# A change to a kernel

A Trainium2 kernel in raw Bass. Each change is traced through the code before it is run; then its result is given, and at the end why.

## The inputs

From the reference program:

~~~python
kernel_name = 'mk_gnn_resnorm_d2_gnn_r8_345a8e'
~~~

The reference program's inputs, by name, type and shape:

~~~text
x: float32 [12500, 256]
src: int32 [212500]
dst: int32 [212500]
edge_attr_16: float32 [212500, 16]
edge_weight: float32 [212500]
L0_gnn_W1: float32 [256, 256]
L0_gnn_b1: float32 [256]
L0_gnn_W2: float32 [256, 256]
L0_gnn_b2: float32 [256]
L0_gnn_gamma: float32 [256]
L0_gnn_beta: float32 [256]
L0_gnn_eps_gin: float32 []
L1_gnn_weight: float32 [256, 256]
~~~

## The kernel

This version passes the check below. Parts that the changes do not touch are left out, as marked.

~~~python
from contextlib import ExitStack
import numpy as np
import concourse.bass as bass
from concourse import mybir
P = 128
D = 256
KH = D // P
WIDE = D + 16
PAIR = 2 * P
RING = 32
HALF = RING // 2
AHEAD = HALF // 2
TWO = 2
# ... lines 14 to 17 left out
BW = 2
SUPER = 18
COLS = 2 * SUPER
THIRDS = 3
SPAN = COLS // THIRDS
PARTS = 6
HEADS = 4
WIDTH = COLS // PARTS
BATCH = 8
TILE_ONES = BATCH + TWO
ALONE = 2 * TWO + BATCH
# ... lines 29 to 45 left out
def gnn(nc, x, src, dst, edge_weight, w1, b1, w2, b2, gamma, beta, eps_gin, w3, lists, stage_dram, z_dram, x1_dram, out):
    f32, i32, bf16 = mybir.dt.float32, mybir.dt.int32, mybir.dt.bfloat16
# ... lines 48 to 50 left out
    ds = bass.ds
    N, E = x.shape[0], src.shape[0]
    NT = -(-N // P)
    LAST = N - (NT - 1) * P
    NP, ROUNDS, PADP, NB = edge_sizes(E)
    ROWS = NB * P
    NBK, SPARE, ENTRIES = list_sizes(N, E)
    NB1 = NBK + 1
# ... lines 59 to 62 left out
    BUCKET = BW * P
    assert NT == NBK * BW and NS * SUPER <= ROWS and NBK + COLS * P // SLOTS <= P and 2 * NS + 4 == NT and (-(-CHUNKS // (2 * RING)) + 1) * RING <= ROWS + RING
    assert RING == 32 and BATCH == 8 and NT % 2 == 0 and GROUP * XBUFS <= RING
# ... lines 66 to 68 left out
    WORK = COLS * NBK // 2 + COLS * NBK // 4 + 2 * PARTS * WIDTH * P
    ZEROS = ENTRIES // (P * P)
    LG = NT - (NG - 1) * GROUP
    assert BUCKET * GROUP * P == 1 << 17 and EARLY % 2 == 0 and EARLY < NG - 3
    assert NG % 2 == 1 and NG > XBUFS and LG == 2 and (N - (NG - 1) * GROUP * P) % LG == 0
    ctx = ExitStack()
    with ctx:
        def sb(name, shape, dt):
            return ctx.enter_context(nc.sbuf_tensor(name, shape, dt))
        def sem(name):
            return ctx.enter_context(nc.semaphore(name))
        x_pair = sb("x_pair", [P, 2, 2, D], f32)
        z_pair = sb("z_pair", [P, 2, KH, 2 * P], f32)
        ring_rows = sb("ring", [P, RING, 2, WIDE], f32)
        ring = ring_rows[:, :, :, 0:D]
        summands = ring_rows[:, :, :, 0:D + 1]
        ring_self = ring_rows[:, :, :, D]
        srcT = sb("srcT", [P, ROWS + RING, 2], i32)
        dstT = sb("dstT", [P, ROWS, 2], f32)
        wT = sb("wT", [P, ROWS, 2], f32)
        selfT = sb("selfT", [P, ROWS, 2], f32)
# ... lines 90 to 102 left out
        bucket_i = sb("bucket_i", [P, COLS], i32)
        local_i = sb("local_i", [P, COLS], i32)
        pad = sb("pad", [P, COLS], f32)
        bucket_f = sb("bucket_f", [P, COLS], f32)
        row_total = sb("row_total", [P, THIRDS, NB1], bf16)
        within = sb("within", [P, COLS], f32)
        key = sb("key", [P, COLS], f32)
        runs_i = sb("runs_i", [P, NB1], i32)
        runs_to = sb("runs_to", [P, NB1], f32)
        run_at = sb("run_at", [P, NB1], f32)
        first_slot = sb("first_slot", [P, NB1], f32)
        many = sb("many", [P, NB1], f32)
        place_f = sb("place_f", [P, COLS], f32)
        place_i = sb("place_i", [P, COLS], i32)
        parts_i = sb("parts_i", [P, 2, COLS], i32)
# ... lines 118 to 120 left out
        ranks_f = sb("ranks_f", [P, THIRDS + 1, NB1], f32)
        slot_is = sb("slot_is", [P, 2, WIDTH, SLOTS], f32)
        filled = sb("filled", [P, NB1], f32)
        shifted = sb("shifted", [P, NB1 + 1], f32)
        jump = sb("jump", [P, NB1], f32)
        chosen = sb("chosen", [P, NB1], f32)
        taken = sb("taken", [P, NB1], f32)
        target_f = sb("target_f", [P, NS], f32)
        run_bucket = sb("run_bucket", [P, NS], f32)
        run_begin = sb("run_begin", [P, NS], f32)
        begin_row = sb("begin_row", [P, NB1], f32)
        region_i = sb("region_i", [P, NB1], i32)
        run_offset = sb("run_offset", [P, 1], f32)
        target = sb("target", [P, NS], i32)
        packed = sb("packed", [P, 2, 2 * SLOTS], f32)
        chunk_at = sb("chunk_at", [P, BLOCKS], f32)
# ... lines 137 to 149 stand in the diff
        idx = sb("idx", [P, RING, 2], i32)
        ident = sb("ident", [P, P], f32)
        self_term = sb("self_term", [P, P], f32)
        iota_f = sb("iota_f", [P, BUCKET], f32)
        part_i = sb("part_i", [P, 1], i32)
        part_f = sb("part_f", [P, 1], f32)
        iota_i = work[:, 0:BUCKET].bitcast(i32)
        limit_i = work[:, BUCKET:BUCKET + NT + 1].bitcast(i32)
        col_i = work[:, 2000:2000 + SPAN * SPAN].bitcast(i32).rearrange("p (a b) -> p a b", a=SPAN)
        limit = work[:, 3400:3400 + NT + 1]
        sweep_i = work[0:1, 3600:3600 + NT + 1].bitcast(i32)
        sweep_f = work[0:1, 3800:3800 + NT + 1]
        below = work[:, 512:512 + NB * 2 * NT].rearrange("p (b a t) -> p b a t", a=2, t=NT)
        ones = sb("ones", [P, 1], f32)
        zeros = sb("zeros", [1, 2 * D], bf16)
        unsorted_p = sb("unsorted_p", [P, 1], f32)
        row = work[0:1, 4000:4000 + 12 * (NT + 1)].rearrange("p (a t) -> p a t", a=12)
        row_i = work[0:1, 5200:5200 + 3 * NT].bitcast(i32).rearrange("p (a t) -> p a t", a=3)
        flag = sb("flag", [1, 3], f32)
        table = sb("table", [1, NT, 10], mybir.dt.uint16)
        sweeps = sb("sweeps", [1, 1], i32)
        w1s = sb("w1s", [P, KH, D], f32)
        w2s = sb("w2s", [P, KH, D], f32)
        w3s = work[:, 8704:8704 + KH * D].rearrange("p (k n) -> p k n", k=KH)
        cols = sb("cols", [P, 4, KH], f32)
# ... lines 175 to 177 left out
        agg = sb("agg", [P, 2, D], f32)
        aggT = sb("aggT", [P, KH, 2 * P], f32)
        hidT = sb("hidT", [P, KH, 2 * P], f32)
        zstats = sb("zstats", [P, KH, DUOS, 6], f32)
        zmv = sb("zmv", [P, KH, 2], f32)
        zsd = sb("zsd", [P, KH], f32)
        zrstd = sb("zrstd", [P, KH], f32)
        scale = sb("scale", [P, KH], f32)
        shift = sb("shift", [P, KH], f32)
        ring_flat = ring_rows[:, :, :, :].rearrange("p a c d -> p (a c d)")
        z_group = ring_flat[:, 0:XBUFS * GROUP * D].rearrange("p (g m f n) -> p g m f n", g=XBUFS, m=GROUP // 2, f=KH)
        x_group = ring_flat[:, XBUFS * GROUP * D:2 * XBUFS * GROUP * D].rearrange("p (g t d) -> p g t d", g=XBUFS, t=GROUP)
        zn = ones_flat[:, 0:2 * GROUP * D].rearrange("p (b f n) -> p b f n", b=2, f=KH)
# ... lines 191 to 195 left out
        ps = ctx.enter_context(nc.psum_tensor("ps", [P, 8, 512], f32))
        acc = [ps[:, b, 0:D] for b in range(2)]
        acc_wide = [ps[:, b, 0:D + 1] for b in range(2)]
# ... lines 199 to 202 left out
        p_rank = ps[:, 0, D + 1:D + 1 + (THIRDS + 1) * NB1].rearrange("p (q j) -> p q j", j=NB1)
# ... lines 204 to 210 left out
        bucket_nodes = flat[:, 0:BUCKET]
        p_base = flat[:, rest:rest + THIRDS * NB1].rearrange("p (q j) -> p q j", j=NB1)
        rest += THIRDS * NB1
        p_packed = flat[:, rest:rest + 2 * COLS].rearrange("p (f c) -> p f c", f=2)
        assert rest + 2 * COLS <= 1024
        p_counts = ps[0:1, 5, 0:2 * NT]
        p_unsorted = ps[:, 6, 0:1]
        member = work[:, 0:COLS * NBK // 2].bitcast(bf16).rearrange("p (c j) -> p c j", j=NBK)
        half_sum = work[:, COLS * NBK // 2:COLS * NBK // 2 + COLS * NBK // 4].bitcast(bf16).rearrange("p (q c j) -> p q c j", q=THIRDS, j=NBK)
        at_of_run = COLS * NBK // 2 + COLS * NBK // 4
        at_values = at_of_run + PARTS * WIDTH * P
        of_run = work[:, at_of_run:at_values].rearrange("p (b c n) -> p b c n", b=PARTS, n=P)
        values = work[:, at_values:at_values + PARTS * WIDTH * P].rearrange("p (b c n f) -> p b c n f", b=PARTS, n=SLOTS, f=2)
        assert at_values + PARTS * WIDTH * P == WORK and NS * 2 * SLOTS <= WORK
        all_runs = work[:, 0:NS * 2 * SLOTS].rearrange("p (s n) -> p s n", s=NS)
        rows2 = work[:, 0:BLOCKS * 2 * P].rearrange("p (b n f) -> p b n f", n=P, f=2)
        ring_f = ring_rows[:, :, :, :].rearrange("p a c d -> p (a c d)")
        assert BLOCKS * 2 * P <= NS * 2 * SLOTS and NS * 2 * SLOTS + 4 * P <= 8704 and RING * 2 <= 4 * P and LG <= 2
        EARLY_CHUNKS = 2 * RING
        p_keys = ps[:, 0, D:D + P]
        p_most = ps[0:1, 0, D + P:D + 2 * P]
        most = sb("most", [P, 1], f32)
        most_i = sb("most_i", [1, STEPS], i32)
        normed_by = sb("normed_by", [1, STEPS], mybir.dt.uint16)
        key_i = work[:, NS * 2 * SLOTS:NS * 2 * SLOTS + 4 * P].bitcast(i32)
        idx2 = srcT[:, :, :].rearrange("p r c -> p (r c)")
        into2 = dstT[:, :, :].rearrange("p r c -> p (r c)")
        w2T = wT[:, :, :].rearrange("p r c -> p (r c)")
        acc2 = [ps[:, b, :] for b in range(2)]
# ... lines 240 to 250 stand in the diff
        sumT = work[:, BW * D:2 * BW * D].rearrange("p (t k n) -> p t k n", t=BW, k=KH)
        one_list = NB * PAIR
        as_list = lambda of, at: of[:, at:at + one_list].rearrange("p (b e) -> p b e", b=NB)
        src_i = as_list(ring_f, HALF * 2 * WIDE).bitcast(i32)
        src_f = as_list(ring_f, HALF * 2 * WIDE + one_list)
        dst_i = as_list(ones_flat, 0).bitcast(i32)
        next_i = as_list(ones_flat, one_list).bitcast(i32)
        down_f = as_list(ones_flat, 2 * one_list)
        dst_f = as_list(work, NS * 2 * SLOTS)
        w_f = as_list(work, NS * 2 * SLOTS + one_list)
        assert NS * 2 * SLOTS + 2 * one_list <= WORK
# ... lines 262 to 274 left out
        s_setup = sem("s_setup")
# ... lines 276 to 331 left out
        s_chunks = sem("s_chunks")
# ... lines 333 to 345 left out
        s_landed2 = sem("s_landed2")
        s_onehot2 = sem("s_onehot2")
        s_added2 = sem("s_added2")
# ... lines 349 to 360 left out
        s_vn = sem("s_vn")
        s_y = sem("s_y")
        s_out = sem("s_out")
        s_passed = {e.engine: sem(f"s_passed_{n}") for n, e in (("dve", nc.vector), ("sp", nc.sync), ("pool", nc.gpsimd), ("act", nc.scalar), ("pe", nc.tensor))}
        block = ctx.enter_context(nc.Block())
        def entry(eng, j, columns):
            _, values = nc.values_load_multi_w_load_instructions(
# ... lines 368 to 376 stand in the diff
        FIRST_SLOT = XBUFS - (NG - XBUFS) % XBUFS
        def slot_of(g):
            return (g + FIRST_SLOT) & (XBUFS - 1)
        def x_tile(g, t):
            return x_group[:, ds(slot_of(g), 1), t, :].rearrange("p a d -> p (a d)")
# ... lines 382 to 388 stand in the diff
        def _(sp):
            def edges(to, of, count, at, s):
                rows, rest = divmod(count, PAIR)
                full = rows // P
                n = 0
                if full:
                    sp.dma_start(to[:, 0:full, :], of[at:at + full * P * PAIR].rearrange("(b p e) -> p b e", p=P, e=PAIR)).then_inc(s, 16)
                    n += 1
                if rows % P:
                    sp.dma_start(to[0:rows % P, full, :], of[at + full * P * PAIR:at + rows * PAIR].rearrange("(p e) -> p e", e=PAIR)).then_inc(s, 16)
                    n += 1
                if rest:
                    sp.dma_start(to[rows % P:rows % P + 1, rows // P, 0:rest], of[at + rows * PAIR:at + count].rearrange("(p e) -> p e", p=1)).then_inc(s, 16)
# ... lines 402 to 419 left out
            for t in range(0, NT, GROUP):
                n = min(GROUP, NT - t)
                sp.dma_start(x1_dram[t * P:(t + n) * P, :].rearrange("(t p) d -> p t d", p=P),
                             zero_row[:, :].unsqueeze(1).to_broadcast([P, n, D])).then_inc(s_x1_zero, 16)
            sp.wait_ge(s_table, 1)
            n_sweeps = sp.value_load(sweeps[0:1, 0:1], min_val=1, max_val=NT)
# ... lines 426 to 478 left out
            rounds2 = sp.value_load(rounds_i[0:1, 0:1], min_val=2, max_val=-(-CHUNKS // (2 * RING)))
            pairs2 = sp.value_load(rounds_i[0:1, 1:2], min_val=0, max_val=CHUNKS // 2)
            def load_idx2(row, h):
                sp.dma_start(idx[:, h * HALF:(h + 1) * HALF, :], srcT[:, ds(row + h * HALF, HALF), :]).then_inc(s_idx2[h], 16)
            def landed2(r, g):
                with sp.If(r * RING + g * TWO < pairs2):
                    sp.wait_ge(s_row2[g], r * (32 * TWO) + 32 * TWO)
                    sp.sem_inc(s_landed2, TWO)
# ... lines 487 to 501 left out
        def _(pool):
# ... lines 503 to 506 left out
            nc.gpsimd.memset(srcT[:, ROWS:ROWS + RING, :], 0).then_inc(s_fill, 1)
            nc.gpsimd.iota(part_i[:, :], pattern=[[0, 1]], base=0, channel_multiplier=1).then_inc(s_iota, 1)
            nc.gpsimd.iota(iota_i, pattern=[[1, BUCKET]], base=0, channel_multiplier=0).then_inc(s_iota, 1)
# ... lines 510 to 564 left out
            pool.wait_ge(s_chunks, 1)
# ... lines 566 to 581 left out
            _, normed = nc.values_load_multi_w_load_instructions(
# ... lines 583 to 599 left out
            with pool.Fori(1, rounds2) as r:
                for h in range(2):
                    pool.wait_ge(s_idx2[h], r * 16)
                    stand(pool)
                    for q in range(h * HALF, (h + 1) * HALF, TWO):
                        with pool.If(r * RING + q < pairs2):
                            pool.wait_ge(s_added2, r * RING + q + 2)
# ... lines 607 to 609 left out
        def _(dve):
            done = [0]
            def setup(ins):
                done[0] += 1
                ins.then_inc(s_setup, 1)
            def sync():
                dve.wait_ge(s_setup, done[0])
# ... lines 617 to 636 left out
            nc.vector.memset(zeros[:, :], 0.0).then_inc(s_const, 1)
# ... lines 638 to 649 left out
            lo, end, slo, send, new, tmp, rep, off = (row[0:1, k, 0:NT] for k in range(8))
# ... lines 651 to 719 left out
            def members(k):
# ... lines 721 to 724 left out
                nc.vector.tensor_scalar(bucket_i[:, :], src_k, 8, None, ALU.arith_shift_right).then_inc(s_sort, 1)
                nc.vector.tensor_scalar(local_i[:, :], src_k, BUCKET - 1, None, ALU.bitwise_and).then_inc(s_sort, 1)
                nc.vector.tensor_scalar(pad[:, :], dst_k, float(BIG), None, ALU.is_ge).then_inc(s_sort, 1)
# ... lines 728 to 758 left out
            def places(k, fore):
# ... lines 760 to 768 left out
                nc.vector.tensor_scalar(runs_i[:, :], total, float(SLOTS - 1), None, ALU.add).then_inc(s_sort, 1)
                after(k, n0 + 2)
                nc.vector.tensor_scalar(runs_i[:, :], runs_i[:, :], 6, None, ALU.arith_shift_right).then_inc(s_sort, 1)
                after(k, n0 + 3)
                nc.vector.tensor_tensor_scan(runs_to[:, :], many[:, :], runs_i[:, :], 0.0, ALU.mult, ALU.add).then_inc(s_sort, 1)
                after(k, n0 + 4)
                nc.vector.tensor_tensor(run_at[:, :], runs_to[:, :], runs_i[:, :], ALU.subtract).then_inc(s_sort, 1)
                after(k, n0 + 5)
                if fore:
                    nc.vector.scalar_tensor_tensor(out=first_slot[:, :], in0=runs_to[:, :], scalar=float(SLOTS), in1=total,
                                                   op0=ALU.mult, op1=ALU.subtract).then_inc(s_sort, 1)
                else:
                    nc.vector.tensor_scalar(first_slot[:, :], run_at[:, :], float(SLOTS), None, ALU.mult).then_inc(s_sort, 1)
# ... lines 782 to 784 left out
                nc.vector.tensor_tensor(shifted[:, 1:NB1 + 1], filled[:, :], first_slot[:, :], ALU.subtract).then_inc(s_sort, 1)
                after(k, n0 + 8)
                of_third(0)
                nc.vector.tensor_tensor(jump[:, :], shifted[:, 1:NB1 + 1], shifted[:, 0:NB1], ALU.subtract).then_inc(s_sort, 1)
                nc.vector.tensor_tensor(filled[:, :], filled[:, :], total, ALU.add).then_inc(s_sort, 1)
# ... lines 790 to 794 left out
                nc.vector.scalar_tensor_tensor(out=taken[:, :], in0=run_at[:, :], scalar=part_f[:, 0:1], in1=many[:, :],
                                               op0=ALU.is_le, op1=ALU.mult,
                                               accum_out=run_bucket[:, ds(k, 1)]).then_inc(s_sort, 1)
                nc.vector.scalar_tensor_tensor(out=within[:, :], in0=pad[:, :], scalar=float(P * SLOTS), in1=within[:, :],
# ... lines 799 to 810 left out
                nc.vector.tensor_scalar(parts_i[:, 0, :], place_i[:, :], 6, None, ALU.arith_shift_right).then_inc(s_sort, 1)
                nc.vector.tensor_scalar(parts_i[:, 1, :], place_i[:, :], SLOTS - 1, None, ALU.bitwise_and).then_inc(s_sort, 1)
# ... lines 813 to 822 left out
            def keyed(k, parts, tile=None):
                found = None
                for q in parts:
                    mine = slice(q * WIDTH, (q + 1) * WIDTH)
# ... lines 827 to 840 left out
            MAKES = slice(SHARED, SWEEP + 1)
            def ones_of_tile(j, bank, found):
                shared, new, head, m4, m2, off, sweep = found
                counted = sweep * RING + off
                base = tile_base[:, j:j + 1] if isinstance(j, int) else tile_base[:, ds(j, 1)]
                def equal(to, at, n):
                    at = nc.s_assert_within(at, 0, ROWS - n, skip_runtime_bounds_check_because=IN_RANGE)
                    return nc.vector.scalar_tensor_tensor(
                        out=to.rearrange("p b c n -> p (b c) n"),
# ... lines 850 to 855 left out
                equal(shared_of[bank], shared, 1).then_inc(s_onehot, 1)
                with dve.If(new < m4):
                    with dve.Fori(new, m4, 2 * TWO) as p:
# ... lines 859 to 862 left out
                with dve.If(m4 < head):
                    dve.wait_ge(s_added, m4 + counted + (TILE_ONES - TWO))
                    stand(dve)
                    equal(loop_of[:, 0:TWO], m4, TWO).then_inc(s_onehot, TWO)
                equal(heads_of[bank], head, BATCH)
                equal(last_of[bank], m2, 1).then_inc(s_onehot, TILE_ONES - 1)
            def z_stats(m):
                dve.wait_ge(s_z, m + 1)
                stand(dve)
                for f in range(KH):
# ... lines 873 to 875 left out
            setup(nc.vector.tensor_tensor(selfT[:, :, :], srcT[:, 0:ROWS, :], dstT[:, :, :], ALU.subtract))
# ... lines 877 to 879 left out
            sync()
            nc.vector.tensor_copy(selfT[:, PADP:PADP + RING, :], selfT[:, 0:RING, :]).then_inc(s_selves, 1)
            dve.wait_ge(s_selves, 1)
            setup(nc.vector.tensor_copy(p_iota, iota_f[:, 0:P]))
            sync()
            FLAT_ROWS = SPAN * NBK // NB1
            many_at = flat[:, 0:FLAT_ROWS * NB1].rearrange("p (b j) -> p b j", j=NB1)
# ... lines 887 to 905 stand in the diff
                setup(nc.vector.memset(shifted[:, NB1:NB1 + 1], 0.0))
                sync()
                setup(nc.vector.tensor_tensor(jump[:, :], shifted[:, 1:NB1 + 1], shifted[:, 0:NB1], ALU.subtract))
                sync()
                for n0 in range(0, NS, FLAT_ROWS):
                    for n in range(n0, min(n0 + FLAT_ROWS, NS)):
                        setup(nc.vector.scalar_tensor_tensor(out=many_at[:, n - n0, :], in0=iota_f[:, 0:NB1], scalar=run_bucket[:, n:n + 1],
                                                             in1=jump[:, :], op0=ALU.is_lt, op1=ALU.mult,
                                                             accum_out=run_begin[:, n:n + 1]))
                    sync()
                nc.vector.scalar_tensor_tensor(out=target[:, :], in0=target_f[:, :], scalar=run_offset[:, 0:1], in1=run_begin[:, :],
# ... lines 917 to 937 stand in the diff
                setup(nc.vector.memset(table2[0:1, 0:1, PREV2], 0))
                setup(nc.vector.tensor_copy(table2[0:1, 1:NBK, PREV2], first_pair[0:1, 0:NBK - 1]))
                sync()
                setup(nc.vector.tensor_tensor(taken[0:1, 0:NBK], first_pair[0:1, 0:NBK], batches_i[:, 2, :], ALU.subtract))
                sync()
                setup(nc.vector.tensor_copy(table2[0:1, :, M42], taken[0:1, 0:NBK]))
                for b0 in range(0, BLOCKS, FLAT_ROWS):
                    for b in range(b0, min(b0 + FLAT_ROWS, BLOCKS)):
                        setup(nc.vector.scalar_tensor_tensor(out=many_at[:, b - b0, :], in0=first_chunk[:, :], scalar=chunk_at[:, b:b + 1],
                                                             in1=jump[:, :], op0=ALU.is_le, op1=ALU.mult, accum_out=chunk_row[:, b:b + 1]))
# ... lines 948 to 954 stand in the diff
            def block(k, old, fore):
                members(k)
                if old >= 1:
                    second = keyed(k - 1, range(PARTS // 2), 2 * k + 1)
                else:
                    second = entry(dve, 2 * k + 1, MAKES)
# ... lines 961 to 975 left out
            setup(nc.vector.memset(filled[:, NBK:NB1], float(SPARE + P * SLOTS)))
# ... lines 977 to 993 left out
            for m in range(KH):
                nc.vector.bn_stats(zstats[:, m, DUOS - 1, :], z_pair[:, (DUOS - 1) % 2, m, 0:P + LAST]).then_inc(s_zst, 1)
            dve.wait_ge(s_zst, KH * DUOS)
            for m in range(KH):
# ... lines 998 to 1001 left out
            dve.wait_ge(s_bn, KH)
# ... lines 1003 to 1006 left out
            nc.vector.tensor_tensor(shift[:, :], cols[:, 3, :], shift[:, :], ALU.subtract).then_inc(s_affine, 1)
# ... lines 1008 to 1015 left out
            def add_group(g, size, half):
                for t in range(size):
# ... lines 1018 to 1020 left out
                    nc.vector.scalar_tensor_tensor(
                        out=mine, in0=mine, scalar=2.0, in1=ps[:, half * GROUP + t, 0:D], op0=ALU.mult, op1=ALU.add).then_inc(s_u, 1)
# ... lines 1023 to 1046 left out
            def early_indices():
# ... lines 1048 to 1052 left out
                nc.vector.tensor_scalar(idx[:, :, :].rearrange("p q c -> p (q c)"), key_i[:, 0:EARLY_CHUNKS], 8, None,
                                        ALU.arith_shift_right).then_inc(s_early, 1)
                setup(nc.vector.tensor_scalar(most_i[:, :], most_i[:, :], 17, None, ALU.arith_shift_right))
# ... lines 1056 to 1081 left out
            for n in range(N_INDICES):
                size = min(4, BLOCKS - 4 * n) * P
                mine = slice(4 * n * P, 4 * n * P + size)
                dve.wait_ge(s_rows2T, n + 1)
                setup(nc.vector.tensor_copy(key_i[:, 0:size], ps[:, 2 + n % 2, 0:size]))
                sync()
                setup(nc.vector.tensor_scalar(idx2[:, mine], key_i[:, 0:size], 8, None, ALU.arith_shift_right))
                sync()
# ... lines 1090 to 1096 stand in the diff
                        for c in range(2):
                            last = nc.vector.tensor_scalar(to[:, b, c, :], bucket_nodes, dstT[:, ds(at + b, 1), c], wT[:, ds(at + b, 1), c],
                                                           ALU.is_equal, ALU.mult)
                    last.then_inc(s_onehot2, n)
                with dve.If(new < m4):
                    dve.wait_ge(s_added2, prev_head + RING)
                    stand(dve)
                    for b in range(0, 2 * TWO, TWO):
                        weighted(loop2[:, b:b + TWO], new + b, TWO)
                with dve.If(new + 2 * TWO < m4):
                    with dve.Fori(new + 2 * TWO, m4, 2 * TWO) as p:
                        for b in range(0, 2 * TWO, TWO):
                            dve.wait_ge(s_added2, p + (b + RING - TWO))
                            weighted(loop2[:, b:b + TWO], p + b, TWO)
                with dve.If(m4 < head):
                    dve.wait_ge(s_added2, m4 + (RING - TWO))
                    stand(dve)
                    weighted(loop2[:, 0:TWO], m4, TWO)
                dve.wait_ge(s_added2, new + RING)
                stand(dve)
# ... lines 1117 to 1124 stand in the diff
                stand(dve)
                dve.wait_ge(s_conv, i + 1)
                nc.vector.scalar_tensor_tensor(out=mine, in0=p_conv[:, :, 0:D], scalar=0.0, in1=mine, op0=ALU.max, op1=ALU.add).then_inc(s_res, 1)
                dve.wait_ge(s_res, i + 1)
                stand(dve)
                for t in range(BW):
                    nc.vector.bn_stats(lstats[:, t, :], x1_bucket[:, ds(i & 7, 1), t, :].rearrange("p a d -> p (a d)")).then_inc(s_vst, 1)
                dve.wait_ge(s_vst, (i + 1) * BW)
                stand(dve)
                for t in range(BW):
                    nc.vector.bn_aggr(lmv[:, t, :], lstats[:, t, :]).then_inc(s_vmv, 1)
            def factors(i, late):
                mine = ds((i & 1) * BW, BW)
                dve.wait_ge(s_vsd, i + 1)
                if late:
                    dve.wait_ge(s_y, (i - 1) * BW)
                nc.vector.reciprocal(lrstd[:, mine], lsd[:, 0:BW]).then_inc(s_vrs, 1)
                dve.wait_ge(s_vrs, i + 1)
                stand(dve)
                nc.vector.scalar_tensor_tensor(out=lshift[:, mine], in0=lmv[:, 0:BW, 0], scalar=-1.0, in1=lrstd[:, mine],
# ... lines 1145 to 1166 left out
        def _(pe):
# ... lines 1168 to 1171 left out
            for k, (lists, casts) in enumerate(((src_f, 1), (dst_f, 2), (w_f, 0))):
                if casts:
                    pe.wait_ge(s_cast, casts)
                else:
                    pe.wait_ge(s_w, 16 * ((E // PAIR // P > 0) + (E // PAIR % P > 0) + (E % PAIR > 0)))
                for c in range(2):
                    for b0 in range(0, NB, 4):
# ... lines 1179 to 1181 left out
                        for b in range(b0, b0 + n):
                            last = nc.tensor.transpose(ps[:, banks[n_bank % 4], (b - b0) * P:(b - b0 + 1) * P],
                                                       lists[:, b, c * P:(c + 1) * P], ident[:, :])
                        last.then_inc(s_turned, 1)
# ... lines 1186 to 1195 left out
            def own(k, t, to):
                pe.wait_ge(s_x_pair, k * 16 + (32 if isinstance(k, int) and k == DUOS - 1 else 16))
                nc.tensor.matmul(to, self_term[:, :], x_pair[:, ds(k & 1, 1), t, :].rearrange("p a d -> p (a d)"),
                                 start=False, stop=True).then_inc(s_acc, 1)
            def sum_tile(j, bank, others):
                new, head, m4, m2, off, sweep, end, low, rep = entry(pe, j, slice(NEW, REP + 1))
# ... lines 1202 to 1206 left out
                wide = acc_wide[bank]
                nc.tensor.matmul(wide, zeros[0:1, 0:P], zeros[0:1, 0:D + 1], start=True, stop=False).then_inc(s_added, TILE_ONES)
                def add(p, ones_of, n):
                    for b in range(n):
                        for c in range(2):
                            last = nc.tensor.matmul(wide, ones_of[:, b, c, :], summands[:, ds((p + b) & (RING - 1), 1), c, :].rearrange("p a d -> p (a d)"),
                                                    start=False, stop=False)
                            if b == n - 1 and c == 0:
                                last.then_inc(s_entered, n)
                    return last
                with pe.If(rep > 0):
                    pe.wait_ge(s_onehot, new + counted + 1)
# ... lines 1219 to 1227 left out
                with pe.If(m4 < head):
                    pe.wait_ge(s_landed, m4 + first + TWO)
                    pe.wait_ge(s_onehot, m4 + counted + (TWO + 1))
                    add(m4, loop_of[:, 0:TWO], TWO).then_inc(s_added, TWO)
                pe.wait_ge(s_onehot, head + counted + TILE_ONES)
                pe.wait_ge(s_landed, low + first)
                stand(pe)
                for g in range(HEADS):
                    if g == HEADS // 2:
                        pe.wait_ge(s_landed, end + first)
# ... lines 1238 to 1243 left out
            def turn(m, t):
# ... lines 1245 to 1247 left out
                for k in range(KH):
                    last = nc.tensor.transpose(p_aggT[:, (2 * k + t) * P:(2 * k + t + 1) * P], agg[:, t, k * P:(k + 1) * P], ident[:, :])
                last.then_inc(s_agg_turned, 1)
            def hidden(m, halves=range(KH)):
# ... lines 1252 to 1255 left out
                for f in halves:
                    for k in range(KH):
                        last = nc.tensor.matmul(p_hid[:, f * 2 * P:(f + 1) * 2 * P], w1s[:, k, f * P:(f + 1) * P], aggT[:, k, :],
                                                start=(k == 0), stop=(k == KH - 1))
                if KH - 1 in halves:
                    last.then_inc(s_hid, 1)
            def output(m, halves=range(KH)):
# ... lines 1263 to 1266 left out
                for f in halves:
                    for k in range(KH):
                        last = nc.tensor.matmul(p_out[:, f * 2 * P:(f + 1) * 2 * P], w2s[:, k, f * P:(f + 1) * P], hidT[:, k, :],
                                                start=(k == 0), stop=(k == KH - 1))
                if KH - 1 in halves:
                    last.then_inc(s_zp, 1)
            def ranks(k):
                pe.wait_ge(s_member, k + 1)
                nc.tensor.matmul(p_rank[:, 0:THIRDS, :], after_bf[:, :], row_total[:, :, :], start=False, stop=True, skip_group_check=True)
                for later in range(1, THIRDS + 1):
                    last = nc.tensor.matmul(p_rank[:, later:THIRDS + 1, :], ones_bf[:, :], row_total[:, 0:THIRDS + 1 - later, :],
                                            start=False, stop=True, skip_group_check=True)
                last.then_inc(s_rank, 1)
            def pack(k, first, last_one):
                for q in range(first, last_one):
                    pe.wait_ge(s_values, PARTS * k + q + 1)
                    for c in range(WIDTH):
                        last = nc.tensor.matmul(p_pack, of_run[:, q, c, :], values[:, q, c, :, :].rearrange("p n f -> p (n f)"),
                                                start=(q == 0 and c == 0), stop=(q == PARTS - 1 and c == WIDTH - 1),
                                                skip_group_check=True)
                    last.then_inc(s_quarter, 1)
# ... lines 1288 to 1333 left out
            pe.sem_inc(s_added2, RING)
# ... lines 1335 to 1347 left out
            def turn_group(g, size, half, first):
# ... lines 1349 to 1352 left out
                for t in range(size):
                    for m in range(KH):
                        last = nc.tensor.transpose(ps[:, half * GROUP + t, m * P:(m + 1) * P],
                                                   zn[:, half, m, 0:size * P].rearrange("p (n t) -> p t n", t=size)[:, t, :], ident[:, :])
                    last.then_inc(s_znT, 1)
# ... lines 1358 to 1370 left out
            def turn_lists():
                pe.wait_ge(s_rows2, 16 * (BLOCKS - 1))
                for column in range(2):
                    for m in range(N_INDICES):
# ... lines 1375 to 1377 left out
                        elif n >= N_INDICES + 2:
                            pe.wait_ge(s_list2, n - 1 - N_INDICES)
                        for b in range(4 * m, min(4 * m + 4, BLOCKS)):
                            last = nc.tensor.transpose(ps[:, 2 + n % 2, (b - 4 * m) * P:(b - 4 * m + 1) * P],
                                                       rows2[:, b, :, column], ident[:, :])
                        last.then_inc(s_rows2T, 1)
            turn_lists()
# ... lines 1385 to 1394 stand in the diff
                    for b in range(n):
                        for c in range(2):
                            for t in range(BW):
                                last = nc.tensor.matmul(to[:, t * D:(t + 1) * D], ones_of[:, b, c, t * P:(t + 1) * P],
                                                        ring[:, ds((p + b) & (RING - 1), 1), c, :].rearrange("p a d -> p (a d)"),
                                                        start=False, stop=True, skip_group_check=True)
                    last.then_inc(s_added2, n)
                with pe.If(new < m4):
                    with pe.Fori(new, m4, 2 * TWO) as p:
                        for b in range(0, 2 * TWO, TWO):
                            add(p + b, loop2[:, b:b + TWO], TWO)
                with pe.If(m4 < head):
                    add(m4, loop2[:, 0:TWO], TWO)
                for g in range(HEADS):
# ... lines 1409 to 1416 stand in the diff
                for t in range(BW):
                    last = nc.tensor.matmul(to[:, t * D:(t + 1) * D], diagonal[:, bank, t, :],
                                            x1_bucket[:, ds(j & 7, 1), t, :].rearrange("p a d -> p (a d)"),
                                            start=False, stop=True, skip_group_check=True)
                last.then_inc(s_acc2, 1)
            def turn2(i):
                pe.wait_ge(s_sum2, i + 1)
                for t in range(BW):
                    for k in range(KH):
                        last = nc.tensor.transpose(p_sumT[:, t, k * P:(k + 1) * P], summed2[:, t, k * P:(k + 1) * P], ident[:, :])
                last.then_inc(s_sum2_turned, 1)
            def conv(i, tiles=range(BW)):
# ... lines 1429 to 1432 left out
                for t in tiles:
                    for k in range(KH):
                        last = nc.tensor.matmul(p_conv[:, t, 0:D], sumT[:, t, k, :], w3s[:, k, :], start=(k == 0), stop=(k == KH - 1))
                if BW - 1 in tiles:
                    last.then_inc(s_conv, 1)
            def bucket(j, bank, n):
# ... lines 1439 to 1441 left out
                def part_b():
                    if n >= 2:
                        conv(j - 2, [1])
                def part_c():
                    if n >= 1:
                        turn2(j - 1)
# ... lines 1448 to 1453 stand in the diff
                bucket(2 * h, 0, 2)
                bucket(2 * h + 1, 1, 2)
            if NBK % 2:
                bucket(NBK - 1, 0, 2)
            conv(NBK - 2)
            turn2(NBK - 1)
            conv(NBK - 1)
        @block.scalar
        def _(act):
            with nc.allow_non_contiguous_dma(reason="the first 16 chunks' indices, 8 KB, once"):
                act.dma_start(idx[:, 0:AHEAD, :].rearrange("p q c -> p (q c)"),
                              src[0:AHEAD * PAIR].rearrange("(n p) -> p n", p=P)).then_inc(s_first, 16)
# ... lines 1466 to 1469 left out
            for to, of in ((w1s, w1), (w2s, w2)):
                act.dma_start(to[:, :, :], of.rearrange("(k p) n -> p k n", p=P)).then_inc(s_weights, 16)
# ... lines 1472 to 1476 left out
            for to in (srcT, dstT, wT):
                for c in range(2):
                    for b0 in range(0, NB, 4):
                        n = min(4, NB - b0)
                        act.wait_ge(s_turned, n_bank + 1)
                        nc.scalar.activation(to[:, b0 * P:(b0 + n) * P, c], ps[:, banks[n_bank % 4], 0:n * P], ACT.Copy).then_inc(s_lists, 1)
                        n_bank += 1
                if to is srcT:
                    act.wait_ge(s_lists, n_bank)
                    for c in range(2):
                        nc.scalar.activation(to[:, PADP:PADP + RING, c], to[:, 0:RING, c], ACT.Copy).then_inc(s_wrap, 1)
            def summed(m, t):
# ... lines 1489 to 1492 left out
                nc.scalar.activation(self_weight[:, ds(2 * m + t, 1)], acc_wide[t][:, D:D + 1], ACT.Copy)
# ... lines 1494 to 1497 left out
            def hidden_out(m):
                act.wait_ge(s_hid, m + 1)
                for f in range(KH):
                    last = nc.scalar.activation(hidT[:, f, :], p_hid[:, f * 2 * P:(f + 1) * 2 * P], ACT.Relu, bias=cols[:, 0, f:f + 1])
                last.then_inc(s_hidT, 1)
            def z_out(m):
                if not (isinstance(m, int) and m < 2):
                    act.wait_ge(s_zst, m * KH - KH)
                    stand(act)
                act.wait_ge(s_zp, m + 1)
                for f in range(KH):
                    last = nc.scalar.activation(z_pair[:, ds(m & 1, 1), f, :].rearrange("p a n -> p (a n)"),
                                                p_out[:, f * 2 * P:(f + 1) * 2 * P], ACT.Identity, bias=cols[:, 1, f:f + 1])
                last.then_inc(s_z, 1)
# ... lines 1512 to 1585 left out
            act.wait_ge(s_bn, KH)
# ... lines 1587 to 1640 left out
            def sums_out(j, bank):
                act.wait_ge(s_acc2, j + 1)
                nc.scalar.activation(summed2.rearrange("p t d -> p (t d)"), acc2[bank], ACT.Copy).then_inc(s_sum2, 1)
            def turned2(i):
                act.wait_ge(s_sum2_turned, i + 1)
                nc.scalar.activation(sumT.rearrange("p t k n -> p t (k n)"), p_sumT[:, :, 0:D], ACT.Copy).then_inc(s_sum2T, 1)
            def deviations_v(i):
                act.wait_ge(s_vmv, (i + 1) * BW)
                nc.scalar.activation(lsd[:, 0:BW], lmv[:, 0:BW, 1], ACT.Sqrt, bias=norm_eps[:, 0:1]).then_inc(s_vsd, 1)
# ... lines 1650 to 1655 left out
            def store(i):
                act.wait_ge(s_y, (i + 1) * BW)
# ... lines 1658 to 1667 left out
            def load_x1(i):
# ... lines 1669 to 1671 left out
                act.dma_start(x1_bucket[:, ds(i & 7, 1), :, :].rearrange("p a t d -> p (a t) d"),
                              x1_dram[ds(i * (BW * P), BW * P), :].rearrange("(t p) d -> p t d", p=P)).then_inc(s_x1_in, 16)
            def diagonals(j, bank):
                for t in range(BW):
                    last = nc.scalar.activation(diagonal[:, bank, t, :], ident[:, :], ACT.Copy, scale=self_weight[:, ds(j * BW + t, 1)])
                last.then_inc(s_diagonal, 1)
# ... lines 1678 to 1728 left out
~~~

## The check

Each version is built for the chip and then run in the instruction-level simulator with its race detector on. The run must end, and the outputs must be finite and agree with the reference within bounds. A version can fail by a data race, a semaphore race, a deadlock, NaN or inf, wrong values, a read of memory that it has not written, or a refusal by the build. The simulator fills memory that was never written with NaN and refuses most reads of bytes that still belong to an earlier tile.

## Change 1, to the kernel above

~~~diff
--- before.py
+++ after.py
@@ -137,13 +137,15 @@
         chunk_at_i = sb("chunk_at_i", [P, BLOCKS], i32)
         chunk_row = sb("chunk_row", [P, BLOCKS], f32)
         chunk_row_i = sb("chunk_row_i", [P, BLOCKS], i32)
-        pairs_i = sb("pairs_i", [P, NB1], i32)
+        chunks_i = sb("chunks_i", [P, NB1], i32)
+        ends_i = sb("ends_i", [1, 3, NB1], i32)
         first_chunk = sb("first_chunk", [P, NB1], f32)
-        pairs_to = sb("pairs_to", [P, NB1], f32)
-        first_pair = sb("first_pair", [P, NB1], f32)
-        batches_i = sb("batches_i", [1, 3, NBK], i32)
+        chunks_to = sb("chunks_to", [P, NB1], f32)
+        first_pair = sb("first_pair", [1, NB1], f32)
+        body_to = sb("body_to", [1, NBK], f32)
+        batches_i = sb("batches_i", [1, 4, NBK], i32)
         rounds_i = sb("rounds_i", [1, 2], i32)
-        table2 = sb("table2", [1, NBK, 6], mybir.dt.uint16)
+        table2 = sb("table2", [1, NBK, 8], mybir.dt.uint16)
         work = sb("work", [P, WORK], f32)
         zero_row = sb("zero_row", [P, D], f32)
         all_ones = work[:, 3200:3200 + P]
@@ -240,11 +242,12 @@
         p_sumT = ps[:, 2:4, :]
         p_conv = ps[:, 4:6, :]
         at_ones = 2 * BW * D
-        ones2 = work[:, at_ones:at_ones + (ALONE + 1) * 2 * BUCKET].rearrange("p (b c n) -> p b c n", c=2, n=BUCKET)
+        ones2 = work[:, at_ones:at_ones + (ALONE + 2) * 2 * BUCKET].rearrange("p (b c n) -> p b c n", c=2, n=BUCKET)
         loop2 = ones2[:, 0:2 * TWO]
         heads2 = ones2[:, 2 * TWO:ALONE]
         last2 = ones2[:, ALONE:ALONE + 1]
-        assert at_ones + (ALONE + 1) * 2 * BUCKET <= 8704 and 8704 + KH * D <= WORK
+        border2 = ones2[:, ALONE + 1:ALONE + 2]
+        assert at_ones + (ALONE + 2) * 2 * BUCKET <= 8704 and 8704 + KH * D <= WORK
         x1_bucket = ones_flat[:, 0:8 * BW * D].rearrange("p (i t d) -> p i t d", t=BW, d=D)
         diagonal = ones_flat[:, 8 * BW * D:8 * BW * D + 2 * BW * P].rearrange("p (b t n) -> p b t n", b=2, t=BW)
         summed2 = work[:, 0:BW * D].rearrange("p (t d) -> p t d", t=BW)
@@ -368,9 +371,9 @@
                 table[0:1, ds(j, 1), columns].rearrange("a t f -> a (t f)"), engines=[eng.engine], min_val=0, max_val=MOST,
                 skip_runtime_bounds_check_because=IN_RANGE)
             return values
-        def entry2(eng, j):
+        def entry2(eng, j, columns):
             _, values = nc.values_load_multi_w_load_instructions(
-                table2[0:1, ds(j, 1), :].rearrange("a t f -> a (t f)"), engines=[eng.engine], min_val=0, max_val=ROWS,
+                table2[0:1, ds(j, 1), columns].rearrange("a t f -> a (t f)"), engines=[eng.engine], min_val=0, max_val=ROWS,
                 skip_runtime_bounds_check_because=IN_RANGE2)
             return values
         N_INDICES = -(-BLOCKS // 4)
@@ -382,7 +385,7 @@
         def stand(eng):
             eng.sem_inc(s_passed[eng.engine], 1)
         SHARED, NEW, HEAD, M4, M2, OFF, SWEEP, END, LOW, REP = range(10)
-        NEW2, M42, HEAD2, M22, END2, PREV2 = range(6)
+        PREV2, NEW2, M42, HEAD2, M22, BODY2, END2, ODD2 = range(8)
         MOST = max(ROUNDS * NT, PADP, TILE_ONES * NT)
         assert MOST < 1 << 16
         @block.sync
@@ -887,19 +890,18 @@
             def bucket_regions():
                 after(NS, 0)
                 setup(nc.vector.tensor_scalar(region_i[:, :], filled[:, :], float(2 * SLOTS + PAIR - 1), None, ALU.add))
-                setup(nc.vector.tensor_scalar(pairs_i[:, :], filled[:, :], float(PAIR - 1), None, ALU.add))
+                setup(nc.vector.tensor_scalar(chunks_i[:, :], filled[:, :], 1.0, float(P - 1), ALU.max, ALU.add))
                 sync()
                 setup(nc.vector.tensor_scalar(region_i[:, :], region_i[:, :], 8, None, ALU.arith_shift_right))
-                setup(nc.vector.tensor_scalar(pairs_i[:, :], pairs_i[:, :], 8, None, ALU.arith_shift_right))
+                setup(nc.vector.tensor_scalar(chunks_i[:, :], chunks_i[:, :], 7, None, ALU.arith_shift_right))
                 sync()
                 setup(nc.vector.tensor_tensor_scan(runs_to[:, :], many[:, :], region_i[:, :], 0.0, ALU.mult, ALU.add))
-                setup(nc.vector.tensor_tensor_scan(pairs_to[:, :], many[:, :], pairs_i[:, :], 0.0, ALU.mult, ALU.add))
+                setup(nc.vector.tensor_tensor_scan(chunks_to[:, :], many[:, :], chunks_i[:, :], 0.0, ALU.mult, ALU.add))
                 sync()
                 setup(nc.vector.tensor_tensor(begin_row[:, :], runs_to[:, :], region_i[:, :], ALU.subtract))
-                setup(nc.vector.tensor_tensor(first_pair[:, :], pairs_to[:, :], pairs_i[:, :], ALU.subtract))
+                setup(nc.vector.tensor_tensor(first_chunk[:, :], chunks_to[:, :], chunks_i[:, :], ALU.subtract))
                 sync()
                 setup(nc.vector.tensor_scalar(begin_row[:, :], begin_row[:, :], 2.0, 2.0, ALU.mult, ALU.add))
-                setup(nc.vector.tensor_scalar(first_chunk[:, :], first_pair[:, :], 2.0, None, ALU.mult))
                 sync()
             def run_targets():
                 setup(nc.vector.tensor_scalar(shifted[:, 1:NBK + 1], begin_row[:, 0:NBK], float(P), None, ALU.mult))
@@ -917,21 +919,36 @@
                                                op0=ALU.add, op1=ALU.add).then_inc(s_targets, 1)
             def chunk_rows():
                 setup(nc.vector.tensor_tensor(shifted[:, 1:NB1 + 1], begin_row[:, :], first_chunk[:, :], ALU.subtract))
+                setup(nc.vector.tensor_scalar(ends_i[:, 0, :], first_chunk[0:1, :], 1.0, None, ALU.add))
+                setup(nc.vector.tensor_scalar(ends_i[:, 1, :], chunks_to[0:1, :], 1.0, None, ALU.add))
+                setup(nc.vector.tensor_copy(ends_i[:, 2, :], chunks_to[0:1, :]))
+                sync()
+                setup(nc.vector.tensor_tensor(jump[:, :], shifted[:, 1:NB1 + 1], shifted[:, 0:NB1], ALU.subtract))
+                setup(nc.vector.tensor_scalar(ends_i[:, 0:2, :], ends_i[:, 0:2, :], 1, None, ALU.arith_shift_right))
+                setup(nc.vector.tensor_scalar(ends_i[:, 2, :], ends_i[:, 2, :], 1, None, ALU.bitwise_and))
+                sync()
+                setup(nc.vector.tensor_tensor(taken[0:1, 0:NBK], ends_i[:, 1, 0:NBK], ends_i[:, 0, 0:NBK], ALU.subtract))
+                setup(nc.vector.tensor_copy(first_pair[:, :], ends_i[:, 0, :]))
+                setup(nc.vector.tensor_copy(table2[0:1, :, END2], ends_i[:, 1, 0:NBK]))
+                setup(nc.vector.tensor_copy(table2[0:1, :, ODD2], ends_i[:, 2, 0:NBK]))
+                sync()
+                setup(nc.vector.tensor_scalar(batches_i[:, 3, :], taken[0:1, 0:NBK], -1.0, 0.0, ALU.add, ALU.max))
                 setup(nc.vector.tensor_scalar(rounds_i[:, 0:1], first_pair[0:1, NBK:NB1], float(RING - 1), float(2 * RING), ALU.add, ALU.max))
                 setup(nc.vector.tensor_copy(rounds_i[:, 1:2], first_pair[0:1, NBK:NB1]))
-                setup(nc.vector.tensor_scalar(batches_i[:, 0, :], pairs_i[0:1, 0:NBK], 1, None, ALU.arith_shift_right))
                 setup(nc.vector.tensor_copy(table2[0:1, :, NEW2], first_pair[0:1, 0:NBK]))
-                setup(nc.vector.tensor_copy(table2[0:1, :, END2], pairs_to[0:1, 0:NBK]))
-                sync()
-                setup(nc.vector.tensor_tensor(jump[:, :], shifted[:, 1:NB1 + 1], shifted[:, 0:NB1], ALU.subtract))
+                sync()
+                setup(nc.vector.tensor_scalar(batches_i[:, 0, :], batches_i[:, 3, :], 1, None, ALU.arith_shift_right))
+                setup(nc.vector.tensor_tensor(body_to[:, :], first_pair[0:1, 0:NBK], batches_i[:, 3, :], ALU.add))
                 setup(nc.vector.tensor_scalar(rounds_i[:, 0:1], rounds_i[:, 0:1], 5, None, ALU.arith_shift_right))
+                sync()
+                setup(nc.vector.tensor_copy(table2[0:1, :, BODY2], body_to[:, :]))
                 setup(nc.vector.tensor_scalar(chosen[0:1, 0:NBK], batches_i[:, 0, :], 2.0, float(BATCH), ALU.mult, ALU.min))
-                setup(nc.vector.scalar_tensor_tensor(out=pairs_to[0:1, 0:NBK], in0=batches_i[:, 0, :], scalar=2.0, in1=first_pair[0:1, 0:NBK],
+                setup(nc.vector.scalar_tensor_tensor(out=body_to[:, :], in0=batches_i[:, 0, :], scalar=2.0, in1=first_pair[0:1, 0:NBK],
                                                      op0=ALU.mult, op1=ALU.add))
                 sync()
                 setup(nc.vector.scalar_tensor_tensor(out=batches_i[:, 1, :], in0=batches_i[:, 0, :], scalar=2.0, in1=chosen[0:1, 0:NBK],
                                                      op0=ALU.mult, op1=ALU.subtract))
-                setup(nc.vector.tensor_tensor(first_pair[0:1, 0:NBK], pairs_to[0:1, 0:NBK], chosen[0:1, 0:NBK], ALU.subtract))
+                setup(nc.vector.tensor_tensor(first_pair[0:1, 0:NBK], body_to[:, :], chosen[0:1, 0:NBK], ALU.subtract))
                 sync()
                 setup(nc.vector.tensor_scalar(batches_i[:, 2, :], batches_i[:, 1, :], TWO, None, ALU.bitwise_and))
                 setup(nc.vector.tensor_copy(table2[0:1, :, HEAD2], first_pair[0:1, 0:NBK]))
@@ -948,7 +965,7 @@
                     sync()
                 setup(nc.vector.tensor_tensor(chunk_row_i[:, :], chunk_row[:, :], chunk_at[:, :], ALU.add))
                 sync()
-                nc.vector.tensor_copy(table2[0:1, :, M22], pairs_to[0:1, 0:NBK]).then_inc(s_chunks, 1)
+                nc.vector.tensor_copy(table2[0:1, :, M22], body_to[:, :]).then_inc(s_chunks, 1)
             def regions_and_targets():
                 bucket_regions()
                 run_targets()
@@ -1090,7 +1107,7 @@
                 nc.vector.scalar_tensor_tensor(out=into2[:, mine], in0=idx2[:, mine], scalar=-float(BUCKET),
                                                in1=ps[:, 2 + n % 2, 0:size], op0=ALU.mult, op1=ALU.add).then_inc(s_keys2, 1)
             def steps2(j):
-                new, m4, head, m2, end, prev_head = entry2(dve, j)
+                prev_head, new, m4, head, m2, body, end = entry2(dve, j, slice(PREV2, END2 + 1))
                 def weighted(to, p, n):
                     at = nc.s_assert_within(p, 0, ROWS - n, skip_runtime_bounds_check_because=IN_RANGE2)
                     for b in range(n):
@@ -1117,8 +1134,10 @@
                 for g in range(HEADS):
                     with dve.If(head + (2 * g + 1) < m2):
                         weighted(heads2[:, 2 * g:2 * g + TWO], head + 2 * g, TWO)
-                with dve.If(m2 < end):
+                with dve.If(m2 < body):
                     weighted(last2, m2, 1)
+                with dve.If(body < end):
+                    weighted(border2, body, 1)
             def finish(i):
                 mine = x1_bucket[:, ds(i & 7, 1), :, :].rearrange("p a t d -> p (a t) d")
                 dve.wait_ge(s_x1_in, i * 16 + 16)
@@ -1385,10 +1404,11 @@
             pe.wait_ge(s_u, NT)
             pe.wait_ge(s_chunks, 1)
             pe.wait_ge(s_w3, 16)
+            def clear(to):
+                nc.tensor.matmul(to, zeros[0:1, 0:P], zeros[0:1, :], start=True, stop=True)
             def sum_bucket(j, bank, others):
-                new, m4, head, m2, end, _ = entry2(pe, j)
-                to = acc2[bank]
-                nc.tensor.matmul(to, zeros[0:1, 0:P], zeros[0:1, :], start=True, stop=True)
+                new, m4, head, m2, body, end, odd = entry2(pe, j, slice(NEW2, ODD2 + 1))
+                to, following = acc2[bank], acc2[1 - bank]
                 def add(p, ones_of, n):
                     pe.wait_ge(s_landed2, p + n)
                     pe.wait_ge(s_onehot2, p + n)
@@ -1409,8 +1429,23 @@
                     with pe.If(head + (2 * g + 1) < m2):
                         add(head + 2 * g, heads2[:, 2 * g:2 * g + TWO], TWO)
                     others[g]()
-                with pe.If(m2 < end):
+                with pe.If(m2 < body):
                     add(m2, last2, 1)
+                clear(following)
+                with pe.If(body < end):
+                    pe.wait_ge(s_landed2, body + 1)
+                    pe.wait_ge(s_onehot2, body + 1)
+                    def border(into, c):
+                        for t in range(BW):
+                            last = nc.tensor.matmul(into[:, t * D:(t + 1) * D], border2[:, 0, c, t * P:(t + 1) * P],
+                                                    ring[:, ds(body & (RING - 1), 1), c, :].rearrange("p a d -> p (a d)"),
+                                                    start=False, stop=True, skip_group_check=True)
+                        return last
+                    with pe.If(odd > 0):
+                        border(following, 1)
+                    with pe.If(odd < 1):
+                        border(to, 1)
+                    border(to, 0).then_inc(s_added2, 1)
                 pe.wait_ge(s_diagonal, j + 1)
                 pe.wait_ge(s_x1_in, j * 16 + 16)
                 stand(pe)
@@ -1448,6 +1483,7 @@
                 def part_d():
                     pass
                 sum_bucket(j, bank, [part_a, part_b, part_c, part_d])
+            clear(acc2[0])
             bucket(0, 0, 0)
             bucket(1, 1, 1)
             with pe.Fori(1, NBK // 2) as h:
~~~

### Trace

1. Hunks in order.
 - Allocation: `pairs_i`/`pairs_to` become `chunks_i`/`chunks_to`. `ends_i` and `body_to` are new, `first_pair` shrinks to one partition, `batches_i` gets a fourth row and `table2` has 8 columns.
 - Views: `ones2` grows by one pair slot, `border2`.
 - `entry2` takes a column slice, and the column numbering changes.
 - `bucket_regions`: counts chunks of 128 with at least one per bucket.
 - `chunk_rows`: derives first pair, end pair, odd bit and body.
 - Last copy: `M22` comes from `body_to`.
 - `steps2`: reads 7 values and builds `border2`.
 - `sum_bucket`: no clear of `to` at entry. It clears `following` (`acc2[1 - bank]`), and the border pair goes into one or both banks.
 - `clear(acc2[0])` before `bucket(0, 0, 0)`.

2. Space. `ALONE` = 4+8 = 12 and `BUCKET` = 256, so `ones2` ends at 1024 + 14*512 = 8192, below 8704 where `w3s` starts. Separate allocations grow by about 20 bytes per `NB1` entry per partition (`ends_i` 12, `body_to` 4, `batches_i` 4), under 1.2 KiB. The total cannot be formed from the printed lines. Earlier users of columns 7680 to 8191 belong to the setup and the sort phase, as do those under `w3s`, and PE waits `s_u` for all `NT` before this phase. No new kind of sharing shows.

3. Table columns. The order is PREV2 0, NEW2 1, M42 2, HEAD2 3, M22 4, BODY2 5, END2 6, ODD2 7. DVE slices 0..6 into `prev_head, new, m4, head, m2, body, end`: seven names, right order. PE slices 1..7 into `new, m4, head, m2, body, end, odd`: also right. All eight columns have a writer, M22 being the one before `s_chunks`.

4. Arithmetic by hand. Let filled = 300, 0, 130, 500. Chunks: (300+127)>>7 = 3, max(0,1)+127>>7 = 1, 2, 4. `first_chunk` = 0,3,4,6; `chunks_to` = 3,4,6,10. First pair = (fc+1)>>1 = 0,2,2,3; end = 2,2,3,5; odd = 1,0,0,0. taken = 2,0,1,2; body length = 1,0,0,1; body = 1,2,2,4.
 - Bucket 0: pair 0 is body. Pair 1 is border: chunk 2 (c=0) to own bank, chunk 3 (c=1) to following. Chunk 3 is bucket 1's only chunk.
 - Bucket 1: no pairs of its own, `body < end` false.
 - Bucket 2: pair 2 is border with odd 0, both halves to own bank.
 - Bucket 3: pair 3 body, pair 4 border, even.
 Every chunk lands once. Could a shared pair reach past the next bucket? The `ALU.max` with 1.0 gives each bucket at least one chunk, so no.

5. Is an empty bucket's one chunk backed by rows? Region = (0+2*64+255)>>8 = 1 pair of rows, so yes. For filled = 257: 3 chunks, region (257+383)>>8 = 2, that is 4 rows. Rows never fall short. Rows minus chunks can drift one more per bucket than before, which moves rows looked up for chunks past the end. `list_sizes`, which sizes `lists`, is left out; that risk stays open but small.

6. The one-hot for c=1 of a shared pair: `into2` is the key minus `BUCKET` times its high part, local to whichever bucket owns the entry, and `weighted` compares with `bucket_nodes` 0..255. It needs no bucket number, so the c=1 half is right for the next bucket.

7. `body_to` in `chunk_rows`. It is written as first+length, then `sync()`, then BODY2 copies it. In the same group, two instructions later, `scalar_tensor_tensor(out=body_to...)` overwrites it. Is this a write racing a read? Both are on VectorE, whose queue the Trainium skill's tensor engine page describes as strict FIFO, with the VectorE page's warning limited to a read after a write. The copy streams its 1-partition operand before the later one starts, with another instruction between. A detector that demanded a wait for same-engine WAR would object; printed lines do not settle that, so it is a residual risk. Other dependencies: `ends_i` shift after sync, `taken` after sync, `batches_i[3]` after sync, `first_pair` overwritten with head only after NEW2, rounds and `body_to` readers have been synced.

8. Head and batches: length L = 5: `batches_i[0]` = 2, chosen = min(4,8) = 4, m2 = first+4, head = first, and `m2 < body` gives last2. L = 12: 6, chosen 8, m2 = first+12, head = first+4, row 1 = 4, m4 = head-(4&2) = head. Same shape as before with body in place of end. `rounds_i` still at least (64)>>5 = 2; `pairs2` = first pair of NBK = end of the last bucket, so every border pair is gathered. In the last bucket an odd chunk sends a spare chunk to a bank nobody reads.

9. DVE reuse of `border2`. Bucket j+1 waits `s_added2 >= new + RING`, and PE starts that semaphore with `RING`. It therefore waits for all pairs below `new`, the previous border included, as previous end = `new`. Also for `last2` and `heads2`. `s_onehot2` rises by 1 for the border, so its value is body+1, matching PE's wait. PE increments once, on the final `border(to, 0)`, after the c=1 matmuls; matmuls complete in program order per the Trainium skill's tensor engine page. `s_added2` totals `end`, so the Pool's refill wait stays reachable. No cycle.

10. Waits before a branch. PE waits `s_landed2` and `s_onehot2`, then enters `pe.If(odd > 0)` with no `stand(pe)`, unlike DVE before its heads. Could the wait be skipped? They execute on the same sequencer before the branch, and exactly one of odd > 0, odd < 1 holds, so a matmul follows either way. `add` also has no `stand`. No loss found.

11. `clear(following)` on bank 1-bank. ACT's `sums_out(j-1)` reads that bank. For j=1: bank 0 is read by `sums_out(0)`, which raises `s_sum2` to 1. PE runs `part_c` → `turn2(0)`, waiting `s_sum2 >= 1`, called unconditionally as `others[2]()` before the clear. For j = NBK-1, `turn2(NBK-2)` likewise. For j=0 nothing has been read in bank 1 since the `s_u` wait. The collision rule of the PSUM page is met.

12. Written bits. `clear` uses start=True over 512 columns and 128 partitions of one bank, setting all bits. Border matmuls then accumulate with start=False, bucket j+1 does not clear again, and the diagonal adds. Bank 0 for the first bucket is cleared by the new call. Within the Fori, bank 0 of bucket 2h is cleared in bucket 2h-1, bank 1 in 2h. The clear never touches `to`, as it is another bank.

13. Operands: int32 shift/and with integer immediates, max then add into int32, uint16 copies below 65536, seven-column loads where nine already occur. All are legal.

14. Weighing: the riskiest new access is the clear of the bank that ACT copies, closed by `pe.wait_ge(s_sum2, i + 1)` in `turn2`. Residual doubts are the same-engine overwrite of `body_to`, the unseen size of `lists` and the unseen SBUF total. The forecast is a pass.

Verdict before the run: it passes the check (chance of passing: 79 in 100).

### Result

The version failed with a data race.

~~~text
RaceCondition: Single-core race (core 0)
WRITE(body_to) without proper synchronization with prior op READ(body_to) which is DVE instruction #3229, but this WRITE is only synchronized with DVE instructions through #3228.
Prior Instruction I-5334 : DVE TensorCopy wait:S[s_setup]>=152 out=[dt.uint16@table2_set+5:[[392, 1], [8, 49]]] in=[dt.float32@body_to_set:[[49, 1], [1, 49]]]  update:S[s_setup]++1
Current Instruction I-5336 : DVE TensorScalarPtr out=[dt.float32@body_to_set:[[49, 1], [1, 49]]] in=[dt.int32@batches_i_set:[[196, 1], [1, 49]], 2, dt.float32@first_pair_set:[[50, 1], [1, 49]]] op0=AluOpType.mult reverse0=False op1=AluOpType.add reverse1=False apply_transpose=False is_tensor_scalar_addr=False is_scalar_tensor_tensor=True is_tensor_tensor_scan=False negate_second_output=False  update:S[s_setup]++1
~~~

## Why change 1 failed

Another version passed the same check. Against the failing version:

~~~diff
--- before.py
+++ after.py
@@ -142,7 +142,7 @@
         first_chunk = sb("first_chunk", [P, NB1], f32)
         chunks_to = sb("chunks_to", [P, NB1], f32)
         first_pair = sb("first_pair", [1, NB1], f32)
-        body_to = sb("body_to", [1, NBK], f32)
+        body_to = sb("body_to", [1, 2, NBK], f32)
         batches_i = sb("batches_i", [1, 4, NBK], i32)
         rounds_i = sb("rounds_i", [1, 2], i32)
         table2 = sb("table2", [1, NBK, 8], mybir.dt.uint16)
@@ -938,17 +938,17 @@
                 setup(nc.vector.tensor_copy(table2[0:1, :, NEW2], first_pair[0:1, 0:NBK]))
                 sync()
                 setup(nc.vector.tensor_scalar(batches_i[:, 0, :], batches_i[:, 3, :], 1, None, ALU.arith_shift_right))
-                setup(nc.vector.tensor_tensor(body_to[:, :], first_pair[0:1, 0:NBK], batches_i[:, 3, :], ALU.add))
+                setup(nc.vector.tensor_tensor(body_to[:, 0, :], first_pair[0:1, 0:NBK], batches_i[:, 3, :], ALU.add))
                 setup(nc.vector.tensor_scalar(rounds_i[:, 0:1], rounds_i[:, 0:1], 5, None, ALU.arith_shift_right))
                 sync()
-                setup(nc.vector.tensor_copy(table2[0:1, :, BODY2], body_to[:, :]))
+                setup(nc.vector.tensor_copy(table2[0:1, :, BODY2], body_to[:, 0, :]))
                 setup(nc.vector.tensor_scalar(chosen[0:1, 0:NBK], batches_i[:, 0, :], 2.0, float(BATCH), ALU.mult, ALU.min))
-                setup(nc.vector.scalar_tensor_tensor(out=body_to[:, :], in0=batches_i[:, 0, :], scalar=2.0, in1=first_pair[0:1, 0:NBK],
+                setup(nc.vector.scalar_tensor_tensor(out=body_to[:, 1, :], in0=batches_i[:, 0, :], scalar=2.0, in1=first_pair[0:1, 0:NBK],
                                                      op0=ALU.mult, op1=ALU.add))
                 sync()
                 setup(nc.vector.scalar_tensor_tensor(out=batches_i[:, 1, :], in0=batches_i[:, 0, :], scalar=2.0, in1=chosen[0:1, 0:NBK],
                                                      op0=ALU.mult, op1=ALU.subtract))
-                setup(nc.vector.tensor_tensor(first_pair[0:1, 0:NBK], body_to[:, :], chosen[0:1, 0:NBK], ALU.subtract))
+                setup(nc.vector.tensor_tensor(first_pair[0:1, 0:NBK], body_to[:, 1, :], chosen[0:1, 0:NBK], ALU.subtract))
                 sync()
                 setup(nc.vector.tensor_scalar(batches_i[:, 2, :], batches_i[:, 1, :], TWO, None, ALU.bitwise_and))
                 setup(nc.vector.tensor_copy(table2[0:1, :, HEAD2], first_pair[0:1, 0:NBK]))
@@ -965,7 +965,7 @@
                     sync()
                 setup(nc.vector.tensor_tensor(chunk_row_i[:, :], chunk_row[:, :], chunk_at[:, :], ALU.add))
                 sync()
-                nc.vector.tensor_copy(table2[0:1, :, M22], body_to[:, :]).then_inc(s_chunks, 1)
+                nc.vector.tensor_copy(table2[0:1, :, M22], body_to[:, 1, :]).then_inc(s_chunks, 1)
             def regions_and_targets():
                 bucket_regions()
                 run_targets()
~~~

The message names a write of `body_to` after a read of it on the same engine. In `chunk_rows`, one group between two `sync()` calls holds `setup(nc.vector.tensor_copy(table2[0:1, :, BODY2], body_to[:, :]))` (I-5334, DVE instruction #3229) and, two instructions later, `scalar_tensor_tensor(out=body_to[:, :], ...)` (I-5336). The copy waits `S[s_setup]>=152`. The overwrite carries no wait, so it is ordered only through #3228. Nothing tells the checker that the copy has finished reading.

The deciding rule comes from the message: an overwrite on VectorE must be synchronized (by a wait or an explicit drain) behind an earlier instruction's read of the same bytes, even on the same engine.

The repair gives `body_to` two rows. The body ends go in row 0, which the BODY2 copy reads; the batch ends go in row 1, which the head subtraction and the M22 copy read. The write and the read no longer share bytes, so the hazard is removed, not hidden.

Harm on a chip is unclear. The tensor engine page calls VectorE's queue strict FIFO, and the VectorE page says that the next operation does not start until the pipe empties, but also that an operation that is not held starts earlier. The stale data between two VectorE operations that it reports as measured comes from reads after writes. Not run on a chip.

The trace in hindsight. Step 7 found the exact pair, kept it only as a residual risk, and argued it away: "The copy streams its 1-partition operand before the later one starts, with another instruction between." The order was taken from the queue being FIFO, which is issue order; the skill page warns that unheld instructions start earlier.

The printed code pointed to the answer. `setup` only increments `s_setup`; the wait is in `sync()`, and no `sync()` stands between the copy and the overwrite. In the code before the change, `pairs_to` was copied to END2, then `sync()` came, and only then was `pairs_to` overwritten. `first_pair` is likewise overwritten by the head a `sync()` after its readers. The change put the BODY2 copy into the group of the overwrite.

Step 9 says that `s_added2` totals `end`; it starts from `pe.sem_inc(s_added2, RING)`, so the total is `end + RING`, and the conclusion stands.

Step 2 leaves out `table2`, whose two more uint16 columns add 4 bytes per bucket. The growth is about 24 bytes per entry, not 20; with the 49 buckets that the message shows it is 1188 bytes, still under 1.2 KiB.

To carry over. When a VectorE buffer is reused for a second value, list its readers and require a wait or an explicit drain between the last read and the overwrite, even on the same engine; an unrelated instruction in between does not order them for the checker.
